# A change to a kernel

A Trainium2 kernel in raw Bass. Each change is traced through the code before it is run; then its result is given, and at the end why.

## The inputs

From the reference program:

~~~python
kernel_name = 'mk_lm_tower_d1_tok_ids1024_r4_292143'
~~~

The reference program's inputs, by name, type and shape:

~~~text
x: int32 [16, 512]
L0_tok_emb0: float32 [5000, 256]
L0_tok_emb1: float32 [5000, 64]
L0_tok_emb2: float32 [40000, 16]
L0_tok_emb3: float32 [217735, 4]
L0_tok_proj0: float32 [256, 256]
L0_tok_proj1: float32 [256, 64]
L0_tok_proj2: float32 [256, 16]
L0_tok_proj3: float32 [256, 4]
L0_attn_nu_log: float32 [256]
L0_attn_theta_log: float32 [256]
L0_attn_B_re: float32 [256, 256]
L0_attn_B_im: float32 [256, 256]
L0_attn_C_re: float32 [256, 256]
L0_attn_C_im: float32 [256, 256]
L0_attn_D_skip: float32 [256]
L0_ffn_clip_x: float32 [1]
L0_ffn_clip_down: float32 [1]
L0_ffn_w_gate: float32 [704, 256]
L0_ffn_w_up: float32 [704, 256]
L0_ffn_w_down: float32 [256, 704]
~~~

## The kernel

This version passes the check below. Parts that the changes do not touch are left out, as marked.

~~~python
from contextlib import ExitStack
import concourse.bass as bass
from concourse import mybir
F32 = mybir.dt.float32
F16 = mybir.dt.float16
BF16 = mybir.dt.bfloat16
I32 = mybir.dt.int32
ALU = mybir.AluOpType
ACT = mybir.ActivationFunctionType
AX = mybir.AxisListType
ALLMAX = bass.bass_isa.ReduceOp.max
P = 128
EPS = 1e-5
QMAX = 127.0
CUTS = (0, 5000, 10000, 50000, 267735)
ROUND = 12582912.0
B_SCALE = 16.0
TAU = 8
LOG2E = 1.4426950408889634
LN2_HI, LN2_LO = 0.693359375, -2.12194440054690583e-4
TWO_PI_HI, TWO_PI_LO = 6.28125, 1.9353071795864769e-3
EXP_C = (1 / 5040, 1 / 720, 1 / 120, 1 / 24, 1 / 6, 0.5, 1.0)
SIN_C = (1 / 362880, -1 / 5040, 1 / 120, -1 / 6)
COS_C = (-1 / 3628800, 1 / 40320, -1 / 720, 1 / 24, -0.5)
def first(n):
    return isinstance(n, int) and n == 0
def lm_tower(nc, x, tables, first_unit, proj, nu_log, theta_log, B_re, B_im, C_re, C_im, D_skip,
             clip_x, clip_down, w_gate, w_up, w_down, out, spill):
    NSEQ, T = x.shape
    D, NH, FF = proj[0].shape[0], nu_log.shape[0], w_gate.shape[0]
    NG, J = NSEQ // 4, T // TAU
    NS = NG * TAU
    NT = 2 * NS
    WID = [p.shape[1] for p in proj]
    KE = sum(WID)
    FC = -(-FF // P)
    NU = NS // 4
    HU = 11 * 512
    assert J == 64 and D == 256 and NH == 256 and sum(WID) == 340 and FF == 5 * P + 64
    with ExitStack() as ctx:
        def sb(name, shape, dt=F32):
            return ctx.enter_context(nc.sbuf_tensor(name, shape, dt))
        arena = sb("arena", [P, 52736])
        def at(start, n, dt=F32):
            v = arena[:, start:start + n]
            return v if dt == F32 else v.bitcast(dt)
        WORK = NU * HU
        Hid = at(0, WORK).rearrange("p (u c t) -> p u c t", c=11, t=512)
        Res = at(WORK - NT * D, NT * D).rearrange("p (n q d) -> p n q d", q=2, d=D)
        Bhi = at(0, 4096, F16).rearrange("p (t k m) -> p t k m", k=2, m=512)
# ... lines 51 to 56 left out
        V = at(14336, 1024).rearrange("p (c r w) -> p c r w", c=2, r=2)
# ... lines 58 to 66 left out
        PT = at(WORK + 3072, 768).rearrange("p (k d) -> p k d", k=3)
# ... lines 68 to 72 left out
        LATE = WORK + 6656
        Mask = at(LATE, 256).rearrange("p (i n) -> p i n", i=4)
        Idx = at(LATE + 256, NT, I32)
        FT = at(LATE + 320, 256).rearrange("p (c r j) -> p c r j", c=2, r=2)
# ... lines 77 to 88 left out
        WT = [at(WORK + 768 * i, 768, BF16).rearrange("p (k i) -> p k i", k=2) for i in range(2)]
        DT = at(WORK + 1536, 768, BF16).rearrange("p (c h) -> p c h", c=FC)
        Z = at(WORK + 2304, 1024).rearrange("p (i d) -> p i d", d=D)
# ... lines 92 to 98 left out
        Ring = [at(WORK + s, 512).rearrange("p (q d) -> p q d", q=2) for s in (5120, 6144, 6656, 7168)]
        Yt = [at(WORK + 512 * i, 512).rearrange("p (q d) -> p q d", q=2) for i in range(3)]
        YtOf = (Yt[0], Yt[1], Yt[0], Yt[2])
        SrowQ = Srow.rearrange("p (o d) -> p o d", o=1).to_broadcast([P, 2, D])
        assert WORK + 7680 == 52736
        idf = sb("idf", [P, P])
        idb = sb("idb", [P, P], BF16)
        RP = sb("RP", [P, 2, TAU])
        SC = sb("SC", [P, 48])
        TMP = at(WORK + 3840, 128)
        LN = at(LATE + 576, 32)
        MM = at(LATE + 640, 2 * NT).rearrange("p (i n) -> p i n", i=2)
# ... lines 111 to 113 left out
        CHK = 5
        def cols(a, n=1):
            return SC[:, a:a + n]
        ARG, E1, AMAX, AMAXA, HMAX, HMAXA = cols(0, 6), cols(6, 6), cols(12), cols(13), cols(14), cols(15)
        SIGX, SIGH = cols(16), cols(17)
        SX, INVX, SH, INVH = cols(18), cols(19), cols(20), cols(21)
        C1, S1, GAM = cols(22, 2), cols(24, 2), cols(26, 2)
        SWD, INVD = cols(28, 2), cols(30, 2)
        EPSC = cols(32)
        HM = sb("HM", [P, 5 * NU])
        SW = sb("SW", [P, 2, FC])
        INVW = sb("INVW", [P, 2, FC])
        psE = ctx.enter_context(nc.psum_tensor("psE", [P, 2, 512], F32))
        psH = ctx.enter_context(nc.psum_tensor("psH", [P, 2, D], F32))
        psX = ctx.enter_context(nc.psum_tensor("psX", [P, 2, 256], F32))
        psB = ctx.enter_context(nc.psum_tensor("psB", [P, 2, 512], F32))
        psC = ctx.enter_context(nc.psum_tensor("psC", [P, 2, 512], F32))
        JOBS = [(0, c) for c in range(5)] + [(None, 5)] + [(1, c) for c in range(5)]
        POOLED = (1, 7)
        NJ, NV = len(JOBS), len(JOBS) - len(POOLED)
        def chunk(j):
            e, c = JOBS[j]
            return 10 if c == 5 else 5 * e + c
        def made(u, j):
            return u * NV + len([i for i in range(j + 1) if i not in POOLED])
        def before(u, j, skip=()):
            for i in range(j - 3, -1, -3):
                if i not in skip:
                    return u, i
            last = [i for i in range(NJ) if i % 3 == j % 3 and i not in skip][-1]
            return None if first(u) else (u - 1, last)
        SilP = at(LATE + 512, 512)
        GateP = [psE[:, 0, :], psE[:, 1, :], psC[:, 0, :]]
        UpP = [psB[:, 0, :], psB[:, 1, :], psC[:, 1, :]]
        YP = [psH[:, :, :], psX[:, :, :]] + [q[:, 0, :].rearrange("p (q d) -> p q d", q=2) for q in (psE, psB)]
        WP = [[psE[:, k, :].bitcast(BF16) for k in range(2)],
              [q[:, :, :].rearrange("p q d -> p (q d)").bitcast(BF16) for q in (psH, psX)]]
        s = {name: ctx.enter_context(nc.semaphore(name)) for name in (
# ... lines 152 to 156 left out
            "w_scaled w_scaling w_int w_ps w_sb var2_ready sd2_ready "
            "amax amax_all x_scale zq zclip x_int xqT_ps xq gate_ps up_ps silu hidden "
            "hmax hmax_all h_scale ones_ready diag_ready srow_ps "
            "up_kept pooled hz hclip hq y_ps y_sb y_copied y_scaled y_added").split()}
        gathered = [ctx.enter_context(nc.semaphore(f"gathered{i}")) for i in range(3)]
        h1_in = [ctx.enter_context(nc.semaphore(f"h1_in{i}")) for i in range(4)]
        stored = [ctx.enter_context(nc.semaphore(f"stored{i}")) for i in range(4)]
        block = ctx.enter_context(nc.Block())
        @block.sync
        def _(sp):
# ... lines 167 to 178 left out
                sp.dma_start(Praw[:, :, k:k + w], p.rearrange("(m p) k -> p m k", p=P)).then_inc(s["proj_in"], 16)
                k += w
            for r, m in ((0, B_re), (1, B_im)):
                sp.dma_start(V[:, :, r, :], m.rearrange("(c p) d -> p c d", p=P)).then_inc(s["B_in"], 16)
            for r, m in ((0, C_re), (1, C_im)):
                sp.dma_start(Craw[:, r, :, :], m.rearrange("(m p) h -> p m h", p=P)).then_inc(s["C_in"], 16)
            sp.dma_start(Drow, D_skip.rearrange("(o n) -> o n", o=1).to_broadcast([P, D])).then_inc(s["D_in"], 16)
            def spill_steps(first, count):
                with sp.Fori(first, first + count) as n:
                    sp.wait_ge(s["h1_kept"], n + 2)
                    sp.dma_start(spill[:, bass.ds(n, 1), :],
                                 Res[:, bass.ds(n, 1), :, :].rearrange("p n q d -> p n (q d)")
                                 ).then_inc(s["spilled"], 16)
            def raw_weights(i, w, there):
                sp.dma_start(Wraw[i][:, 0:5, :], w[0:5 * P, :].rearrange("(r p) k -> p r k", p=P)).then_inc(there, 16)
                for e in range(2):
                    sp.dma_start(Wraw[i][64 * e:64 * e + 64, 5, :], w[5 * P:FF, :]).then_inc(there, 16)
            spill_steps(0, NS - 2 * TAU)
            sp.wait_ge(s["u_ps"], 2 * (NS - 5))
            sp.dma_start(Draw, w_down.rearrange("(m p) i -> p m i", p=P)).then_inc(s["wraw_in"], 16)
            raw_weights(0, w_gate, s["wraw_in"])
            spill_steps(NS - 2 * TAU, 3)
            sp.wait_ge(s["u_ps"], 2 * (NS - 2))
            raw_weights(1, w_up, s["wup_in"])
            spill_steps(NS - 2 * TAU + 3, 2 * TAU - 3)
            sp.wait_ge(s["spilled"], 16 * NS)
            sp.wait_ge(s["h_scale"], 1)
            outv = out.rearrange("(g q b) t d -> g q (b t) d", q=2, b=2).rearrange("g q (p t) d -> g t p q d", t=TAU)
            def load(n, i):
                sp.dma_start(Ring[i].rearrange("p (o q) d -> p o (q d)", o=1), spill[:, bass.ds(n, 1), :]
                             ).then_inc(h1_in[i], 16)
            for i in range(3):
                load(i, i)
            def store_steps(g, last):
                for t in range(TAU):
                    i = t % 4
                    sp.wait_ge(s["y_added"], g * TAU + (t + 1))
                    sp.dma_start(outv[g, t], Ring[i]
                                 ).then_inc(stored[i], 16)
                    if last and t + 3 >= TAU:
                        continue
                    j = (t + 3) % 4
                    if t == 0 and not isinstance(g, int):
                        sp.wait_ge(stored[j], g * 32)
                    elif t or g:
                        sp.wait_ge(stored[j], g * 32 + 16 * ((t + 3) // 4))
                    load(g * TAU + (t + 3), j)
            store_steps(0, False)
            with sp.Fori(1, NG - 1) as g:
                store_steps(g, False)
            store_steps(NG - 1, True)
            for i in range(4):
                sp.wait_ge(stored[i], 16 * NS // 4)
        @block.gpsimd
        def _(pool):
            pool.memset(idf[:, :], 0.0).then_inc(s["ident"], 1)
            pool.wait_ge(s["ident"], 1)
            pool.affine_select(out=idf[:, :], in_=idf[:, :], compare_op=ALU.not_equal, fill=1.0, base=0,
                               pattern=[[-1, P]], channel_multiplier=1).then_inc(s["ident"], 1)
            pool.wait_ge(s["ident"], 2)
            pool.tensor_copy(idb[:, :], idf[:, :]).then_inc(s["ident"], 1)
            pool.memset(EPSC, EPS).then_inc(s["ident"], 1)
            pool.memset(Emb[:, :, KE:384], 0.0).then_inc(s["filled"], 1)
            pool.memset(Car, 0.0).then_inc(s["filled"], 1)
            pool.memset(Loc[:, :, 0, :], 0.0).then_inc(s["filled"], 1)
            pool.memset(A8, 0.0).then_inc(s["filled"], 1)
            def gather(n):
                g, t = divmod(n, TAU)
                if n >= 3:
                    pool.wait_ge(s["masked"], n - 2)
                for q in range(2):
                    c = (2 * g + q) * TAU + t
                    pool.indirect_dma_start(Gat[:, n % 3, q, :], None, tables,
                                            bass.IndirectOffsetOnAxis(ap=Idx[:, c:c + 1], axis=0)
                                            ).then_inc(gathered[n % 3], 16)
            def mask(n):
                g, t = divmod(n, TAU)
                pool.wait_ge(gathered[n % 3], 32 * (n // 3 + 1))
                if n:
                    pool.wait_ge(s["emb_ps"], n)
                k = 0
                for i, w in enumerate(WID):
                    m = Mask[:, i, :].rearrange("p (g t) -> p g t", t=TAU)[:, 2 * g:2 * g + 2, t:t + 1]
                    last = pool.tensor_tensor(Emb[:, :, k:k + w], Gat[:, n % 3, :, 0:w],
                                              m.to_broadcast([P, 2, w]), ALU.mult)
                    k += w
                last.then_inc(s["masked"], 1)
            def residual(n):
                pool.wait_ge(s["x_ready"], n + 1)
                pool.tensor_tensor(Res[:, n, :, :], Xn,
                                   Drow.rearrange("p (o d) -> p o d", o=1).to_broadcast([P, 2, D]),
                                   ALU.mult).then_inc(s["skip_term"], 1)
                pool.wait_ge(s["skip_term"], n + 1)
                pool.tensor_tensor(Res[:, n, :, :], Res[:, n, :, :], Hin, ALU.add).then_inc(s["res_ready"], 1)
            pool.wait_ge(s["index_ready"], 1)
            for n in range(3):
                gather(n)
            for n in range(2):
                mask(n)
                gather(n + 3)
            mask(2)
            gather(5)
            pool.wait_ge(s["D_in"], 16)
            for n in range(NS):
                residual(n)
                if n + 3 < NS:
                    mask(n + 3)
                if n + 6 < NS:
                    gather(n + 6)
            pool.wait_ge(s["amax"], 1)
            pool.partition_all_reduce(AMAXA, AMAX, P, ALLMAX).then_inc(s["amax_all"], 1)
            def product(u, e):
                pool.wait_ge(s["up_kept"], u * 2 + (e + 1))
                h = Hid[:, u, chunk(POOLED[e]), :]
                pool.tensor_tensor(h, h, SilP, ALU.mult).then_inc(s["pooled"], 1)
            with pool.Fori(0, NU) as u:
                for e in range(2):
                    product(u, e)
            pool.wait_ge(s["hmax"], 1)
            pool.partition_all_reduce(HMAXA, HMAX, P, ALLMAX).then_inc(s["hmax_all"], 1)
            with pool.Fori(0, NG) as g:
                for t in range(TAU):
                    i = t % 4
                    pool.wait_ge(h1_in[i], g * 32 + 16 * (t // 4 + 1))
                    if t % 2:
                        pool.wait_ge(s["y_copied"], g * (TAU // 2) + (t // 2 + 1))
                        pool.tensor_tensor(YtOf[i], YtOf[i], SrowQ, ALU.mult).then_inc(s["y_scaled"], 1)
                        pool.wait_ge(s["y_scaled"], g * (TAU // 2) + (t // 2 + 1))
                    else:
                        pool.wait_ge(s["y_sb"], g * (TAU // 2) + (t // 2 + 1))
                    pool.tensor_tensor(Ring[i], Ring[i], YtOf[i], ALU.add).then_inc(s["y_added"], 1)
        @block.scalar
        def _(act):
            act.wait_ge(s["projT_ps"], 1)
            act.activation(PT[:, 0:2, :], psC[:, 0, :].rearrange("p (k d) -> p k d", k=2), ACT.Copy
                           ).then_inc(s["projT_sb"], 1)
            act.activation(TMP[:, 44:45], idf[:, 0:1], ACT.Copy).then_inc(s["h1_kept"], 1)
            act.activation(PT[0:KE - 256, 2, :], psC[0:KE - 256, 1, 0:D], ACT.Copy).then_inc(s["projT_sb"], 1)
            act.wait_ge(s["gamma_sq"], 1)
            act.activation(TMP[:, 0:2], GAM, ACT.Sqrt).then_inc(s["gamma_rt"], 1)
            def embT(n):
                act.wait_ge(s["emb_ps"], n + 1)
                if not first(n):
                    act.wait_ge(s["h_ps"], n)
                act.activation(EmbT, psE[:, :, 0:384], ACT.Copy).then_inc(s["emb_sb"], 1)
            def statistics(n):
                act.wait_ge(s["h_ps"], n + 1)
                if not first(n):
                    act.wait_ge(s["res_ready"], n)
                for q in range(2):
                    last = act.activation(Hin[:, q, :], psH[:, q, :], ACT.Copy, accum_out=LN[:, q:q + 1])
                last.then_inc(s["h_sb"], 1)
                act.wait_ge(s["h_sb"], n + 1)
                act.activation(LN[:, 2:4], LN[:, 0:2], ACT.Copy, scale=-1 / D).then_inc(s["mean1"], 1)
                act.wait_ge(s["mean1"], n + 1)
                if not first(n):
                    act.wait_ge(s["xT_ps"], n)
                for q in range(2):
                    last = act.activation(Xn[:, q, :], Hin[:, q, :], ACT.Square, bias=LN[:, 2 + q:3 + q],
                                          accum_out=LN[:, 4 + q:5 + q])
                last.then_inc(s["var_ready"], 1)
                act.wait_ge(s["var_ready"], n + 1)
                act.activation(LN[:, 6:8], LN[:, 4:6], ACT.Sqrt, scale=1 / D, bias=EPSC).then_inc(s["sd_ready"], 1)
            def normed(n):
                act.wait_ge(s["ln_ready"], n + 1)
                for q in range(2):
                    last = act.activation(Xn[:, q, :], Hin[:, q, :], ACT.Identity, scale=LN[:, 8 + q:9 + q],
                                          bias=LN[:, 10 + q:11 + q])
                last.then_inc(s["x_ready"], 1)
            def x_high(n):
                act.wait_ge(s["xT_ps"], n + 1)
                if not first(n):
                    act.wait_ge(s["u_ps"], 2 * n)
                act.activation(Xhi, psX[:, :, :], ACT.Copy).then_inc(s["x_hi"], 1)
            def put_away(n, src=Hout):
                act.wait_ge(s["h1"], n + 2)
                for q in range(2):
                    last = act.activation(Res[:, n, q, :], src[:, q, :], ACT.Copy, accum_out=LN[:, 12 + q:13 + q])
                last.then_inc(s["sum2"], 1)
                act.wait_ge(s["sum2"], n + 1)
                act.activation(NM2[:, bass.ds(n * 2, 2)], LN[:, 12:14], ACT.Copy, scale=-1 / D)
                act.activation(LN[:, 14:16], LN[:, 12:14], ACT.Copy, scale=-1 / D).then_inc(s["mean2"], 1)
                act.wait_ge(s["mean2"], n + 1)
                for q in range(2):
                    last = act.activation(Junk[q], src[:, q, :], ACT.Square, bias=LN[:, 14 + q:15 + q],
                                          accum_out=LN[:, 16 + q:17 + q])
                last.then_inc(s["h1_kept"], 1)
                act.wait_ge(s["h1_kept"], n + 2)
                act.activation(SQ2[:, bass.ds(n * 2, 2)], LN[:, 16:18], ACT.Copy).then_inc(s["stat2"], 1)
            def step(n, keeps):
                statistics(n + 2)
                embT(n + 3)
                normed(n + 2)
                if keeps:
                    put_away(n - TAU - 1)
                x_high(n + 1)
            act.wait_ge(s["ident"], 4)
            def turn(t):
                act.wait_ge(s["turned"], t + 1)
                for c in range(2):
                    for r in range(2):
                        last = act.activation(Tv[:, c, r, :], V[:, c, 1 - r, :], ACT.Copy, scale=S1[:, c:c + 1])
                last.then_inc(s["turn_terms"], 1)
            def b_high(t):
                act.wait_ge(s["BT_ps"], t + 1)
                act.activation(Bhi[:, t, :, :], psC[:, :, :], ACT.Copy).then_inc(s["B_hi"], 1)
            def turn_c(t):
                act.wait_ge(s["C_turned"], t + 1)
                for c in range(2):
                    for r in range(2):
                        last = act.activation(Tc[:, c, r, :], Ct[:, t, c, 1 - r, :], ACT.Copy, scale=S1[:, c:c + 1])
                last.then_inc(s["C_terms"], 1)
# ... lines 391 to 406 left out
            with act.Fori(0, TAU - 1) as t:
                turn_c(t)
                step(t + TAU + 1, True)
            with act.Fori(2 * TAU, NS - 3) as n:
                step(n, True)
            statistics(NS - 1)
            normed(NS - 1)
# ... lines 414 to 440 left out
            def normed2(k, i):
                if i == 0 and not first(k):
                    act.wait_ge(s["x_int"], k)
                c = k * 4 + i
                act.activation(Z[:, i, :], Res[:, 2 * k + i // 2, i % 2, :], ACT.Identity,
                               scale=A2[:, bass.ds(c, 1)], bias=B2[:, bass.ds(c, 1)]).then_inc(s["zq"], 1)
            def x_ints(k, e):
                act.wait_ge(s["xqT_ps"], k + 1)
                act.activation(Xq[e], psX[:, :, :].bitcast(BF16), ACT.Copy).then_inc(s["xq"], 1)
            def gates(u, more):
                for j, (e, c) in enumerate(JOBS):
# ... lines 452 to 455 left out
                    elif before(u, j, POOLED):
                        act.wait_ge(s["hidden"], made(*before(u, j, POOLED)))
                    act.activation(SilP if j in POOLED else Sil[j % 3], GateP[j % 3], ACT.Silu, scale=SW[:, 0, c:c + 1]
                                   ).then_inc(s["silu"], 1)
                    if j in POOLED:
                        act.wait_ge(s["up_ps"], u * NJ + (j + 1))
                        act.activation(Hid[:, u, chunk(j), :], UpP[j % 3], ACT.Copy, scale=SW[:, 1, c:c + 1]
                                       ).then_inc(s["up_kept"], 1)
                    half, i = (0, j) if j < 5 else (1, j - 6)
# ... lines 465 to 474 left out
            gates(0, 2)
            with act.Fori(1, NU - 1) as u:
                gates(u, 2)
            gates(NU - 1, 0)
            act.wait_ge(s["h_scale"], 1)
            def scaled(u, i):
                a, b = ((10, 11), (0, 5), (5, 10))[i]
                act.activation(Hid[:, u, a:b, :], Hid[:, u, a:b, :], ACT.Copy, scale=INVH).then_inc(s["hz"], 1)
            def copied(u, i):
                act.wait_ge(s["y_ps"], u * 4 + (i + 1))
                if not first(u):
                    act.wait_ge(s["y_added"], u * 4 + (i - 3))
                act.activation(YtOf[i], YP[i], ACT.Copy).then_inc(s["y_copied"], 1)
# ... lines 488 to 490 left out
            def unit(u, more):
                copied(u, 1)
                if more:
                    scaled(u + 2, 0)
                    scaled(u + 2, 1)
                copied(u, 3)
                if more:
                    scaled(u + 2, 2)
            unit(0, True)
            with act.Fori(1, NU - 2) as u:
                unit(u, True)
            for u in range(NU - 2, NU):
                unit(u, False)
        @block.vector
        def _(dve):
            links = [0]
            def link(ins):
                links[0] += 1
                ins.then_inc(s["chain"], 1)
                dve.wait_ge(s["chain"], links[0])
            def ts(*a):
                link(dve.tensor_scalar(*a))
            def tt(*a):
                link(dve.tensor_tensor(*a))
            def stt(*a):
                link(dve.scalar_tensor_tensor(*a))
            def exponential(dst, src, n):
                a, r, q = TMP[:, 0:n], TMP[:, 8:8 + n], TMP[:, 16:16 + n]
                ts(r, src, -87.0, 88.0, ALU.max, ALU.min)
                ts(a, r, LOG2E, ROUND, ALU.mult, ALU.add)
                ts(a, a, -ROUND, None, ALU.add)
# ... lines 522 to 529 left out
            dve.wait_ge(s["ids_in"], 32)
            link(dve.tensor_copy(Idf, Ids))
            for i, cut in enumerate(CUTS):
                last = dve.tensor_scalar(Ge[:, i, :], Idf, float(cut), None, ALU.is_ge)
            link(last)
            link(dve.tensor_tensor(Mask, Ge[:, 0:4, :], Ge[:, 1:5, :], ALU.subtract))
            link(dve.memset(Off, 0.0))
            for i, w in enumerate(WID):
                ts(Term, Idf, float(w // 4), float(first_unit[i] - CUTS[i] * (w // 4)), ALU.mult, ALU.add)
# ... lines 539 to 544 left out
            ts(E1[:, 4:6], E1[:, 4:6], 1.0, None, ALU.add)
            link(dve.reciprocal(SC[:, 16:18], E1[:, 4:6]))
            ts(ARG[:, 0:2], E1[:, 0:2], -1.0, None, ALU.mult)
            ts(ARG[:, 4:6], E1[:, 0:2], -2.0, None, ALU.mult)
            th, a, t, t2 = E1[:, 2:4], TMP[:, 32:34], TMP[:, 34:36], TMP[:, 36:38]
            qs, qc = TMP[:, 38:40], TMP[:, 40:42]
            xa, xr, xq = TMP[:, 0:6], TMP[:, 8:14], TMP[:, 16:22]
            dve.tensor_scalar(xr, ARG, -87.0, 88.0, ALU.max, ALU.min)
            ts(a, th, 1 / (TWO_PI_HI + TWO_PI_LO), ROUND, ALU.mult, ALU.add)
            dve.tensor_scalar(xa, xr, LOG2E, ROUND, ALU.mult, ALU.add)
# ... lines 555 to 579 left out
            dve.tensor_scalar(C1, qs, -2.0, 1.0, ALU.mult, ALU.add)
            stt(TMP[:, 24:30], xq, 1.0, xa, ALU.add, ALU.mult)
            dve.tensor_copy(RP[:, :, 0], TMP[:, 24:26])
            ts(GAM, TMP[:, 28:30], -1.0, 1.0, ALU.mult, ALU.add)
            ts(GAM, GAM, EPS, None, ALU.add)
            dve.memset(TMP[:, 30:31], 0.0).then_inc(s["gamma_sq"], 1)
            def double(re, im, q):
                dve.tensor_tensor(q, im, im, ALU.mult)
                stt(im, im, 2.0, re, ALU.mult, ALU.mult)
                ts(re, q, -2.0, 1.0, ALU.mult, ALU.add)
            double(C1, S1, qs)
            dve.wait_ge(s["gamma_rt"], 1)
            link(dve.reciprocal(TMP[:, 2:4], TMP[:, 0:2]))
            tt(TMP[:, 2:4], TMP[:, 2:4], GAM, ALU.mult)
            tt(TMP[:, 2:4], TMP[:, 2:4], TMP[:, 0:2], ALU.add)
            ts(GAM, TMP[:, 2:4], 0.5 / B_SCALE, None, ALU.mult)
            dve.wait_ge(s["B_in"], 32)
            dve.tensor_scalar(V[:, :, :, :], V[:, :, :, :], B_SCALE, None, ALU.mult).then_inc(s["turned"], 1)
# ... lines 598 to 603 left out
            LNK = 4
            def layernorm(n):
                base = [0]
                def link_ln(ins):
                    base[0] += 1
                    ins.then_inc(s["ln_chain"], 1)
                    dve.wait_ge(s["ln_chain"], n * LNK + base[0])
# ... lines 611 to 621 left out
            def x_low(n):
                dve.wait_ge(s["x_hi"], n + 1)
                dve.tensor_tensor(Xlo, psX[:, :, :], Xhi, ALU.subtract).then_inc(s["x_lo"], 1)
            def scan(n, t):
                if not (isinstance(n, int) and n < TAU) and n is not t:
                    dve.wait_ge(s["full"], n - (TAU - 1))
                for c in range(2):
                    dve.wait_ge(s["u_ps"], n * 2 + (c + 1))
                    dve.scalar_tensor_tensor(Loc[:, c, t + 1, :], Loc[:, c, t, :], RP[:, c, 0:1], psB[:, c, :],
                                             ALU.mult, ALU.add).then_inc(s["local"], 1)
                dve.wait_ge(s["local"], n * 2 + 2)
            def carries(g, c):
                base = [c * CHK]
                def link_c(ins):
                    base[0] += 1
                    ins.then_inc(s["coarse"], 1)
                    dve.wait_ge(s["coarse"], g * (2 * CHK) + base[0])
# ... lines 639 to 661 left out
            def complete(n, t, full=Full, buffers=1):
                if not first(n):
                    dve.wait_ge(s["c_ps"], (n + 1 - buffers) * 2)
                for c in range(2):
                    last = dve.scalar_tensor_tensor(full[:, c, :], Car[:, c, :, :, :].rearrange("p r b j -> p (r b j)"),
                                                    RP[:, c, t:t + 1] if isinstance(t, int) else RP[:, c, bass.ds(t, 1)],
                                                    Loc[:, c, t + 1, :], ALU.mult, ALU.add)
                last.then_inc(s["full"], 1)
            def residual(n, ps=psC, hout=Hout, buffers=1):
                dve.wait_ge(s["c_ps"], n * 2 + 2)
                dve.wait_ge(s["res_ready"], n + 1)
                dve.wait_ge(s["h1_kept"], n + 2 - buffers)
                if not first(n):
                    dve.wait_ge(s["stat1"], n)
                dve.tensor_tensor(hout, Res[:, n, :, :], ps[:, :, 0:D], ALU.add).then_inc(s["h1"], 1)
            def extremes(n, hout=Hout):
                dve.wait_ge(s["h1"], n + 2)
                dve.tensor_reduce(MM[:, 0, bass.ds(n * 2, 2)], hout, AX.X, ALU.max)
                dve.tensor_reduce(MM[:, 1, bass.ds(n * 2, 2)], hout, AX.X, ALU.min).then_inc(s["stat1"], 1)
            dve.wait_ge(s["filled"], 4)
            dve.memset(TMP[:, 0:1], 0.0).then_inc(s["h1"], 1)
            def b_low(t):
                dve.wait_ge(s["B_hi"], t + 1)
                dve.tensor_tensor(Blo[:, t, :, :], psC[:, :, :], Bhi[:, t, :, :], ALU.subtract).then_inc(s["B_lo"], 1)
            def turn(t):
                dve.wait_ge(s["turn_terms"], t + 1)
                dve.wait_ge(s["BT_ps"], t + 1)
                for c in range(2):
                    for r in range(2):
                        last = dve.scalar_tensor_tensor(V[:, c, r, :], V[:, c, r, :], C1[:, c:c + 1], Tv[:, c, r, :],
                                                        ALU.mult, ALU.subtract if r else ALU.add)
                last.then_inc(s["turned"], 1)
            def turn_c(t):
                dve.wait_ge(s["C_terms"], t + 1)
                for c in range(2):
                    for r in range(2):
                        last = dve.scalar_tensor_tensor(Ct[:, t + 1, c, r, :], Ct[:, t, c, r, :], C1[:, c:c + 1],
                                                        Tc[:, c, r, :], ALU.mult, ALU.subtract if r else ALU.add)
                last.then_inc(s["C_turned"], 1)
            def angles(m):
                k = min(m, J - 1 - m)
                for c in range(2):
                    for i, im in ((0, 1), (1, 0)):
                        last = dve.tensor_scalar(FTt[:, i, c, 0:k], FT[:, c, 1, 1:1 + k], FT[:, c, im, m:m + 1],
                                                 None, ALU.mult)
                link(last)
                for c in range(2):
                    for i in range(2):
                        last = dve.scalar_tensor_tensor(FT[:, c, i, m + 1:m + 1 + k], FT[:, c, 0, 1:1 + k],
                                                        FT[:, c, i, m:m + 1], FTt[:, i, c, 0:k], ALU.mult,
                                                        ALU.add if i else ALU.subtract)
                link(last)
            layernorm(0)
            x_low(0)
            b_low(0)
            layernorm(1)
            for t in range(TAU):
# ... lines 719 to 721 left out
                if t == 0:
                    e8re, e8im = TMP[:, 40:42], TMP[:, 42:44]
                    dve.tensor_copy(e8re, C1)
                    link(dve.tensor_copy(e8im, S1))
                    for _ in range(3):
                        double(e8re, e8im, TMP[:, 38:40])
                    dve.memset(FT[:, :, 0, 0:1], 1.0)
                    dve.memset(FT[:, :, 1, 0:1], 0.0)
                    dve.tensor_copy(FT[:, :, 0, 1], e8re)
                    link(dve.tensor_copy(FT[:, :, 1, 1], e8im))
                elif t < 6:
                    if t == 1:
                        angles(1)
                    angles(2 ** t)
                elif t == 6:
                    for a, b in ((0, 1), (1, 2), (3, 4)):
                        for c in range(2):
                            last = dve.tensor_scalar(RP[:, c, a + 1:a + 1 + b], RP[:, c, 0:b], RP[:, c, a:a + 1],
                                                     None, ALU.mult)
                        link(last)
                    for c in range(2):
                        blocks = A8[:, c, :].rearrange("p (b j) -> p b j", j=J)[:, :, 1:J]
                        last = dve.tensor_scalar(blocks, blocks, RP[:, c, TAU - 1:TAU], None, ALU.add)
                    link(last)
                scan(t, t)
                x_low(t + 1)
                if t < TAU - 1:
                    b_low(t + 1)
            def opening(g, n, reads):
                carries(g - 1, 0)
                layernorm(n + 2)
                if reads:
                    residual(n - TAU - 1)
                carries(g - 1, 1)
                x_low(n + 1)
                complete(n - TAU, 0)
                scan(n, 0)
                if reads:
                    extremes(n - TAU - 1)
            def step(n, t, more=2):
                if more > 1:
                    layernorm(n + 2)
                residual(n - TAU - 1)
                complete(n - TAU, t)
                extremes(n - TAU - 1)
                scan(n, t)
                if more:
                    x_low(n + 1)
            opening(1, TAU, False)
            turn_c(0)
            step(TAU + 1, 1)
            with dve.Fori(1, TAU - 1) as t:
                turn_c(t)
                step(t + (TAU + 1), t + 1)
            dve.wait_ge(s["C_turned"], TAU)
            with dve.Fori(2, NG - 1) as g:
                opening(g, g * TAU, True)
                with dve.Fori(1, TAU) as t:
                    step(g * TAU + t, t)
            opening(NG - 1, NS - TAU, True)
            with dve.Fori(1, TAU - 3) as t:
                step(t + (NS - TAU), t)
            dve.wait_ge(s["wraw_in"], 16 * 4)
            dve.tensor_reduce(SWD, Draw, AX.X, ALU.max, apply_absolute_value=True)
            link(dve.tensor_reduce(SW[:, 0, :], Wraw[0], AX.X, ALU.max, apply_absolute_value=True))
            step(NS - 3, TAU - 3)
            dve.wait_ge(s["wup_in"], 16 * 3)
            link(dve.tensor_reduce(SW[:, 1, :], Wraw[1], AX.X, ALU.max, apply_absolute_value=True))
            dve.tensor_scalar(SW[:, :, :], SW[:, :, :], 1 / QMAX, None, ALU.mult)
            ts(SWD, SWD, 1 / QMAX, None, ALU.mult)
            dve.reciprocal(INVW[:, :, :], SW[:, :, :])
            dve.reciprocal(INVD, SWD).then_inc(s["w_scaled"], 1)
            step(NS - 2, TAU - 2, 1)
            step(NS - 1, TAU - 1, 0)
            carries(NG - 1, 0)
            residual(NS - 1 - TAU)
            carries(NG - 1, 1)
            complete(NS - TAU, 0)
            extremes(NS - 1 - TAU)
            dve.wait_ge(s["res_ready"], NS)
            complete(NS - TAU + 1, 1, Full2, 2)
            def last_pair(t):
                n = NS - TAU + t
                residual(n, psC, Hout, 1 if t == 0 else 2)
                if t + 2 < TAU:
                    complete(n + 2, t + 2, Full, 2)
                extremes(n, Hout)
                residual(n + 1, psB, Hout2, 2)
                if t + 3 < TAU:
                    complete(n + 3, t + 3, Full2, 2)
                extremes(n + 1, Hout2)
            dve.wait_ge(s["w_scaling"], 1)
            for i in range(2):
                dve.tensor_scalar(Wint[i], Wraw[i], ROUND, -ROUND, ALU.add, ALU.add)
            dve.tensor_scalar(Dint[:, :, 0:FF], Draw, ROUND, -ROUND, ALU.add, ALU.add)
            dve.tensor_scalar(Dint[:, :, FF:FF + 64], Draw[:, :, FF - 64:FF], ROUND, -ROUND, ALU.add, ALU.add
                              ).then_inc(s["w_int"], 1)
            last_pair(0)
            last_pair(2)
            last_pair(4)
            last_pair(6)
            dve.wait_ge(s["stat1"], NS)
            dve.wait_ge(s["stat2"], NS)
            dve.tensor_scalar(V2, SQ2, 1 / D, EPS, ALU.mult, ALU.add).then_inc(s["var2_ready"], 1)
            link(dve.tensor_tensor(T2[:, 0, :], MM[:, 0, :], NM2, ALU.add))
            link(dve.scalar_tensor_tensor(T2[:, 1, :], MM[:, 1, :], -1.0, NM2, ALU.mult, ALU.subtract))
            tt(T2[:, 0, :], T2[:, 0, :], T2[:, 1, :], ALU.max)
            dve.wait_ge(s["sd2_ready"], 1)
            link(dve.reciprocal(A2, Y2))
            tt(V2, V2, A2, ALU.mult)
            tt(V2, V2, A2, ALU.mult)
            ts(V2, V2, -0.5, 1.5, ALU.mult, ALU.add)
            tt(A2, A2, V2, ALU.mult)
            tt(T2[:, 0, :], T2[:, 0, :], A2, ALU.mult)
            dve.tensor_reduce(AMAX, T2[:, 0, :], AX.X, ALU.max).then_inc(s["amax"], 1)
            dve.wait_ge(s["amax_all"], 1)
            ts(SX, AMAXA, SIGX, 1 / QMAX, ALU.mult, ALU.mult)
            link(dve.reciprocal(INVX, SX))
            ts(A2, A2, INVX, None, ALU.mult)
            tt(B2, NM2, A2, ALU.mult)
            dve.tensor_scalar(SW[:, :, :], SW[:, :, :], SX, None, ALU.mult).then_inc(s["x_scale"], 1)
            def largest(u, i):
                a, b = ((2, 5), (0, 2), (10, 11), (7, 10), (5, 7))[i]
                dve.tensor_reduce(HM[:, bass.ds(u * 5 + i, 1)], Hid[:, u, a:b, :], AX.XY, ALU.max,
                                  apply_absolute_value=True)
            def x_round(k):
                dve.wait_ge(s["zq"], k * 4 + 4)
                dve.tensor_scalar(Z, Z, QMAX, -QMAX - 1.0, ALU.min, ALU.max).then_inc(s["zclip"], 1)
                dve.wait_ge(s["zclip"], k + 1)
                if not first(k):
                    dve.wait_ge(s["xqT_ps"], k)
                dve.tensor_scalar(Xint, Z, ROUND, -ROUND, ALU.add, ALU.add).then_inc(s["x_int"], 1)
            def hidden(u, more):
                for j, (e, c) in enumerate(JOBS):
                    if j not in POOLED:
                        dve.wait_ge(s["silu"], u * NJ + (j + 1))
                        dve.wait_ge(s["up_ps"], u * NJ + (j + 1))
                        dve.scalar_tensor_tensor(Hid[:, u, chunk(j), :], UpP[j % 3], SW[:, 1, c:c + 1], Sil[j % 3],
                                                 ALU.mult, ALU.mult).then_inc(s["hidden"], 1)
                    if j == 2 and not first(u):
                        dve.wait_ge(s["pooled"], u * 2)
                        largest(u - 1, 4)
                    if j in (4, 10) and more:
                        x_round(u * 2 + (2 if j == 4 else 3))
                    if j == 5:
                        dve.wait_ge(s["hidden"], made(u, j))
                        largest(u, 0)
                    if j == 6:
                        dve.wait_ge(s["pooled"], u * 2 + 1)
                        largest(u, 1)
                    if j == 8:
                        largest(u, 2)
                    if j == 10:
                        dve.wait_ge(s["hidden"], made(u, j))
                        largest(u, 3)
            x_round(0)
            x_round(1)
            dve.wait_ge(s["spilled"], 16 * NS)
            hidden(0, True)
            with dve.Fori(1, NU - 1) as u:
                hidden(u, True)
            hidden(NU - 1, False)
            dve.wait_ge(s["pooled"], 2 * NU)
            largest(NU - 1, 4)
            link(dve.memset(Yt[0], 1.0))
            link(dve.memset(TMP[:, 0:1], 0.0))
            dve.tensor_reduce(HMAX, HM[:, :], AX.X, ALU.max).then_inc(s["hmax"], 1)
            for m in range(2):
                last = dve.tensor_scalar(Yt[1][:, 0, m * P:(m + 1) * P], idf[:, :], SWD[:, m:m + 1], None, ALU.mult)
            last.then_inc(s["diag_ready"], 1)
            dve.wait_ge(s["hmax_all"], 1)
            ts(SH, HMAXA, SIGH, 1 / QMAX, ALU.mult, ALU.mult)
            dve.wait_ge(s["srow_ps"], 1)
            dve.tensor_scalar(Srow, psH[:, 0, :], SH, None, ALU.mult)
            dve.reciprocal(INVH, SH).then_inc(s["h_scale"], 1)
            def integers(u, i, odd):
                a, b = ((10, 11), (0, 5), (5, 10))[i]
                dve.wait_ge(s["hz"], u * 3 + (i + 1))
                dve.tensor_scalar(Hid[:, u, a:b, :], Hid[:, u, a:b, :], QMAX, -QMAX - 1.0, ALU.min, ALU.max
                                  ).then_inc(s["hclip"], 1)
                dve.wait_ge(s["hclip"], u * 3 + (i + 1))
                if i == 0:
                    if isinstance(u, int) and u == 1:
                        dve.wait_ge(s["hq"], 3)
                    elif not first(u):
                        dve.wait_ge(s["y_ps"], (u - 1) * 4)
                dve.tensor_scalar(Hq[odd][:, a:b, :], Hid[:, u, a:b, :], ROUND, -ROUND, ALU.add, ALU.add
                                  ).then_inc(s["hq"], 1)
            def results(u, i):
                dve.wait_ge(s["y_ps"], u * 4 + (i + 1))
                if i > 1 or not first(u):
                    dve.wait_ge(s["y_added"], u * 4 + i - 1)
                dve.tensor_tensor(YtOf[i], YP[i], SrowQ, ALU.mult).then_inc(s["y_sb"], 1)
            def unit(u, odd):
                integers(u + 1, 0, 1 - odd)
                results(u, 0)
                integers(u + 1, 1, 1 - odd)
                results(u, 2)
                integers(u + 1, 2, 1 - odd)
            for i in range(3):
                integers(0, i, 0)
            unit(0, 0)
            with dve.Fori(0, NU // 2 - 1) as v:
                unit(v * 2 + 1, 1)
                unit(v * 2 + 2, 0)
            for i in (0, 2):
                results(NU - 1, i)
        @block.tensor
        def _(pe):
            pe.wait_ge(s["ident"], 3)
            pe.wait_ge(s["proj_in"], 64)
            for m in range(2):
                for k in range(2):
                    pe.transpose(psC[:, 0, k * D + m * P:k * D + (m + 1) * P], Praw[:, m, k * P:(k + 1) * P], idf[:, :])
                last = pe.transpose(psC[0:KE - 256, 1, m * P:(m + 1) * P], Praw[:, m, 256:KE], idf[:, :])
            last.then_inc(s["projT_ps"], 1)
            pe.wait_ge(s["C_in"], 32)
            for c in range(2):
                for r in range(2):
                    for m in range(2):
                        last = pe.transpose(psB[:, c, r * D + m * P:r * D + (m + 1) * P],
                                            Craw[:, r, m, c * P:(c + 1) * P], idf[:, :])
            last.then_inc(s["CT_ps"], 1)
            def emb(n):
                pe.wait_ge(s["masked"], n + 1)
                if not first(n):
                    pe.wait_ge(s["emb_sb"], n)
                for q in range(2):
                    for k in range(3):
                        last = pe.transpose(psE[:, q, k * P:(k + 1) * P], Emb[:, q, k * P:(k + 1) * P], idf[:, :])
                last.then_inc(s["emb_ps"], 1)
            def project(n):
                pe.wait_ge(s["emb_sb"], n + 1)
                if not first(n):
                    pe.wait_ge(s["h_sb"], n)
                for q in range(2):
                    for k in range(3):
                        w = P if k < 2 else KE - 256
                        last = pe.matmul(psH[:, q, :], EmbT[0:w, q, k * P:(k + 1) * P], PT[0:w, k, :],
                                         start=k == 0, stop=k == 2)
                last.then_inc(s["h_ps"], 1)
            def x_turned(n):
                pe.wait_ge(s["x_ready"], n + 1)
                if not first(n):
                    pe.wait_ge(s["x_lo"], n)
                for q in range(2):
                    for k in range(2):
                        last = pe.transpose(psX[:, k, q * P:(q + 1) * P], Xn[:, q, k * P:(k + 1) * P], idf[:, :])
                last.then_inc(s["xT_ps"], 1)
            def drive(n, t):
                pe.wait_ge(s["x_lo"], n + 1)
                if not first(n):
                    pe.wait_ge(s["local"], n * 2)
                for c in range(2):
                    for r in range(2):
                        m = (2 * c + r) * P
                        j = 0
                        for k in range(2):
                            for w, v in ((Bhi, Xhi), (Bhi, Xlo), (Blo, Xhi)):
                                last = pe.matmul(psB[:, c, r * D:(r + 1) * D], w[:, t, k, m:m + P], v[:, k, :],
                                                 start=j == 0, stop=j == 5)
                                j += 1
                    last.then_inc(s["u_ps"], 1)
# ... lines 985 to 1002 left out
            def b_turned(t):
                pe.wait_ge(s["turned"], t + 1)
                if not first(t):
                    pe.wait_ge(s["B_lo"], t)
                for c in range(2):
                    for r in range(2):
                        for k in range(2):
                            m = (2 * c + r) * P
                            last = pe.transpose(psC[:, k, m:m + P], V[:, c, r, k * P:(k + 1) * P], idf[:, :])
                last.then_inc(s["BT_ps"], 1)
# ... lines 1013 to 1016 left out
            def step(n, t, more, before):
                if more > 1:
                    project(n + 2)
                if more > 2:
                    emb(n + 3)
                if more:
                    x_turned(n + 1)
                if before is not None:
                    for q in range(2):
                        read_out(n - TAU - 1, before, q)
                drive(n, t)
            def first_group(t):
                project(t + 2)
                emb(t + 3)
                x_turned(t + 1)
                b_turned(t + 1)
                drive(t, t)
# ... lines 1034 to 1055 left out
            def last_outputs(ts):
                for t in ts:
                    for q in range(2):
                        read_out(t + (NS - TAU), t, q, True)
            last_outputs(range(2))
            pe.wait_ge(s["w_int"], 1)
# ... lines 1062 to 1074 left out
            def x_turned2(k):
                pe.wait_ge(s["x_int"], k + 1)
                if not first(k):
                    pe.wait_ge(s["xq"], k)
                ps = psX[:, :, :].bitcast(BF16)
                for i in range(4):
                    for h in range(2):
                        last = pe.transpose(ps[:, h, i * P:(i + 1) * P], Xint[:, i, h * P:(h + 1) * P], idb[:, :])
                last.then_inc(s["xqT_ps"], 1)
            def products(i, j, ps, done):
                e, c = JOBS[j]
                for b in (0, 1) if c == 5 else (e,):
                    p, w = (slice(64 * b, 64 * b + 64), 64) if c == 5 else (slice(0, P), P)
                    for h in range(2):
                        last = pe.matmul(ps[p, :], WT[i][:, h, c * P:c * P + w], Xq[b][:, h, :],
                                         start=h == 0, stop=h == 1)
                last.then_inc(done, 1)
            def gate(u, j):
                if j in (0, 5):
                    pe.wait_ge(s["xq"], u * 2 + (1 if j == 0 else 2))
                if before(u, j):
                    v, i = before(u, j)
                    pe.wait_ge(s["silu"], v * NJ + (i + 1))
                products(0, j, GateP[j % 3], s["gate_ps"])
            def gate_up(u, more):
                for j in range(NJ):
                    gate(u, j)
                    if before(u, j):
                        v, i = before(u, j)
                        if i in POOLED:
                            pe.wait_ge(s["up_kept"], v * 2 + (POOLED.index(i) + 1))
                        else:
                            pe.wait_ge(s["hidden"], made(v, i))
                    products(1, j, UpP[j % 3], s["up_ps"])
                    if j == 2 or (j == 8 and more):
                        x_turned2(u * 2 + (1 if j == 2 else 2))
            pe.wait_ge(s["w_sb"], 6)
            x_turned2(0)
            gate_up(0, True)
            with pe.Fori(1, NU - 1) as u:
                gate_up(u, True)
            gate_up(NU - 1, False)
            pe.wait_ge(s["diag_ready"], 1)
            pe.matmul(psH[:, 0, :], Yt[0].rearrange("p q d -> p (q d)")[:, 0:P], Yt[1][:, 0, :], start=True, stop=True
                      ).then_inc(s["srow_ps"], 1)
            def unit(u, odd):
# ... lines 1121 to 1138 left out
            unit(1, 1)
            with pe.Fori(1, NU // 2) as v:
                unit(v * 2, 0)
                unit(v * 2 + 1, 1)
def kernel(**inputs):
# ... lines 1144 to 1148 left out
    def given(name, a):
        a = np.ascontiguousarray(a)
        arrays[name] = a
        return nc.dram_tensor(name, a.shape, mybir.dt.from_np(a.dtype), kind="ExternalInput").ap()
# ... lines 1153 to 1163 left out
    out = nc.dram_tensor("out", (b, t, d), F32, kind="ExternalOutput").ap()
    spill = nc.dram_tensor("spill", (P, b * t // 256, 2 * d), F32).ap()
    lm_tower(nc, x, tables, first_unit, proj, *ssm, *ffn, out, spill)
    return run_bass_kernel_spmd(nc, [arrays], core_ids=[0]).results[0]["out"]
~~~

## The check

Each version is built for the chip and then run in the instruction-level simulator with its race detector on. The run must end, and the outputs must be finite and agree with the reference within bounds. A version can fail by a data race, a semaphore race, a deadlock, NaN or inf, wrong values, a read of memory that it has not written, or a refusal by the build. The simulator fills memory that was never written with NaN and refuses most reads of bytes that still belong to an earlier tile.

## Change 1, to the kernel above

~~~diff
--- before.py
+++ after.py
@@ -271,11 +271,13 @@
                 pool.wait_ge(s["skip_term"], n + 1)
                 pool.tensor_tensor(Res[:, n, :, :], Res[:, n, :, :], Hin, ALU.add).then_inc(s["res_ready"], 1)
             pool.wait_ge(s["index_ready"], 1)
-            for n in range(3):
+            for n in range(2):
                 gather(n)
-            for n in range(2):
-                mask(n)
-                gather(n + 3)
+            mask(0)
+            gather(2)
+            gather(3)
+            mask(1)
+            gather(4)
             mask(2)
             gather(5)
             pool.wait_ge(s["D_in"], 16)
@@ -842,8 +844,8 @@
             dve.tensor_scalar(SW[:, :, :], SW[:, :, :], SX, None, ALU.mult).then_inc(s["x_scale"], 1)
             def largest(u, i):
                 a, b = ((2, 5), (0, 2), (10, 11), (7, 10), (5, 7))[i]
-                dve.tensor_reduce(HM[:, bass.ds(u * 5 + i, 1)], Hid[:, u, a:b, :], AX.XY, ALU.max,
-                                  apply_absolute_value=True)
+                return dve.tensor_reduce(HM[:, bass.ds(u * 5 + i, 1)], Hid[:, u, a:b, :], AX.XY, ALU.max,
+                                         apply_absolute_value=True)
             def x_round(k):
                 dve.wait_ge(s["zq"], k * 4 + 4)
                 dve.tensor_scalar(Z, Z, QMAX, -QMAX - 1.0, ALU.min, ALU.max).then_inc(s["zclip"], 1)
@@ -882,10 +884,9 @@
                 hidden(u, True)
             hidden(NU - 1, False)
             dve.wait_ge(s["pooled"], 2 * NU)
-            largest(NU - 1, 4)
-            link(dve.memset(Yt[0], 1.0))
-            link(dve.memset(TMP[:, 0:1], 0.0))
+            link(largest(NU - 1, 4))
             dve.tensor_reduce(HMAX, HM[:, :], AX.X, ALU.max).then_inc(s["hmax"], 1)
+            dve.memset(Yt[0], 1.0)
             for m in range(2):
                 last = dve.tensor_scalar(Yt[1][:, 0, m * P:(m + 1) * P], idf[:, :], SWD[:, m:m + 1], None, ALU.mult)
             last.then_inc(s["diag_ready"], 1)
~~~

### Trace

1. The diff, hunk by hunk.
 - Pool prologue: the order becomes gather 0, gather 1, mask 0, gather 2, gather 3, mask 1, gather 4, mask 2, gather 5. It touches `Gat` slots 0 to 2, `Emb`, `gathered[0..2]`, `masked` and `emb_ps`.
 - `largest` now returns its `tensor_reduce`. Operands are unchanged.
 - Tail of the vector block: `largest(NU - 1, 4)` is wrapped in `link`. The linked memset of `TMP[:, 0:1]` is gone. The memset of `Yt[0]` loses its link and moves behind the `HMAX` reduce. It touches `HM`, `HMAX`, `Yt[0]`, `chain`, `hmax` and `diag_ready`.

2. Can a wait in the new prologue fail to be met? `gather(n)` has `if n >= 3: pool.wait_ge(s["masked"], n - 2)`.
 - gather(0), gather(1), gather(2): no wait.
 - mask(0): `gathered[0]` >= 32, supplied by the two DMAs of gather(0). It has no `emb_ps` wait, since n is 0. Its last product raises `masked` to 1.
 - gather(3): `masked` >= 1, supplied by mask(0), which is already issued.
 - mask(1): `gathered[1]` >= 32 from gather(1), then `emb_ps` >= 1. PE's emb(0) needs `masked` >= 1 and no later gather, so it can arrive. `masked` becomes 2.
 - gather(4): `masked` >= 2, from mask(1).
 - mask(2): `gathered[2]` >= 32 from gather(2), issued three entries earlier, and `emb_ps` >= 2. PE's emb(1) needs `masked` 2 and `emb_sb` 1, and ACT's `embT` supplies the latter without needing gather(4). `masked` becomes 3.
 - gather(5): `masked` >= 3, from mask(2).
 Each gather still precedes its mask, so no cycle is formed here.

3. Can two gathers in flight share a semaphore so that a wait is met by the wrong increments? The Trainium skill's DMA page warns that a count can be filled by another DMA's partial completions. On `gathered[0]`, gather(3) is issued only after `masked` >= 1, and mask(0) increments that only past its own wait for 32. So the values 33 to 64 come after that wait is over. `gathered[1]` has gather(4) behind `masked` >= 2, and `gathered[2]` has gather(5) behind `masked` >= 3. The two DMAs inside one gather do share a semaphore, but the wait is for the full 32, which needs both.

4. Are the bytes of a `Gat` slot safe? gather(3) overwrites slot 0, which mask(0) reads with four products. `masked` is raised on the last of them, and the wait stands before the overwrite. Could a Q7 core still be reading for an earlier product of mask(0)? Each core takes its own share of the instructions in order, and completion of the last needs all cores, so every core has finished the earlier ones. gather(2) now goes out later than before, into slot 2, which nothing reads until mask(2) after its `gathered[2]` wait. gather(3) precedes mask(1) but goes into slot 0, while mask(1) reads slot 1.

5. Steady state: the loop starts with residual(0), mask(3), gather(6). mask(3) waits for `gathered[0]` >= 64, that is, gathers 0 and 3. gather(6) waits for `masked` >= 4, from mask(3). The middle and last trips keep their formulas: at n = NS - 7, gather(NS - 1) waits for `masked` >= NS - 3, raised by mask(NS - 4) in the same trip. The prologue ends with gathers 0 to 5 and masks 0 to 2 issued, as the loop expects.

6. Next, `link(largest(NU - 1, 4))`. Does `largest` return something with `then_inc`? It returns the value of `dve.tensor_reduce`, the same kind as the one carrying `.then_inc(s["stat1"], 1)`. The other calls ignore the return. With u = NU - 1 the index is the constant 5 * NU - 1, the last column of `HM`, which has 5 * NU columns.

7. Do the chain counts stay consistent? `link` increments a Python counter, then waits for that count. All calls of `link` in print are at trace time outside `Fori`. The old tail consumed two numbers and the new one consumes one, and the following `ts(SH, ...)` takes the next number on both sides of its increment and wait. No other engine is printed waiting on `chain`.

8. Is `HM` complete when `dve.tensor_reduce(HMAX, HM[:, :], ...)` reads it? The Trainium skill's Vector page warns that the drain does not make a same-engine read-after-write safe and that a semaphore is needed. The final column is covered by its own increment followed by the wait. The other columns come from earlier reduces in the same queue: largest(NU - 1, 3) at j = 10, largest(NU - 1, 2) at j = 8, and so on. VectorE is a strict FIFO, and the wait is on the completion of an instruction behind them all, so they have finished too. The removed memsets carried the fence for the old order; the link on the reduce itself takes that over.

9. What else did the two removed waits guard? `TMP[:, 0:1]` has no printed reader after this point, so the zero is not needed. `Yt[0]` spans WORK to WORK + 512 and `Yt[1]` WORK + 512 to WORK + 1024, both over `WT[0]` and `WT[1]`, which PE reads in `products`. At j = 10 of the last unit DVE waits for `up_ps` >= NU * NJ, the last of PE's matmuls there, and PE matmuls complete in order. So both the memset and the diagonal writes follow all weight reads.

10. Is the 1.0 in `Yt[0]` there when PE multiplies? PE does `pe.wait_ge(s["diag_ready"], 1)` and then reads `Yt[0]` columns 0 to 127 and `Yt[1][:, 0, :]`. `diag_ready` is raised by the second `tensor_scalar`, two instructions behind the memset in the FIFO. Its completion implies the memset's, just as it implies that of the first diagonal half. The memset and the `tensor_scalar` outputs are disjoint, and neither reads the other.

11. Can the moved memset collide with the Pool reduction now running beside it? `partition_all_reduce(AMAXA...)` is past; the live one reads `HMAX`, column 14 of `SC`, and writes column 15. `Yt` lies in the arena, so nothing overlaps. `HMAX` itself is published by `hmax` on its own completion. Later writers of `Yt[0]`: `results(0, 0)` waits for `y_ps` >= 1 and DVE has waited for `srow_ps` before that, after PE's read of the ones.

12. Left out: PE's `unit`, and the lines defining `Gat`. The changed accesses do not alter what they see, apart from gather(2) being later, and its only printed reader waits for it.

13. Weighing: no fault was found in either place. The riskiest new access is the `HMAX` reduce reading `HM` with both memset links gone; `link(largest(NU - 1, 4))` closes it by increment and wait on the last writer in a FIFO queue. Second is the unlinked `Yt[0]` memset, closed by `last.then_inc(s["diag_ready"], 1)` behind it. The forecast is that the version should pass.

Verdict before the run: it passes the check (chance of passing: 95 in 100).

### Result

The version passed the check.

## Why change 1 passed

A near version failed with a data race:

~~~text
RaceCondition: Single-core race (core 0)
READ(HM) without proper synchronization with prior op WRITE(HM) which is DVE instruction #958, but this READ is only synchronized with DVE instructions through #957.
Prior Instruction I-3658 : DVE TensorReduce wait:S[hidden]>=72 out=[dt.float32@HM_set+38:[[40, 128], [1, 1]]] in=[dt.float32@arena_set+43008:[[52736, 128], [512, 3], [1, 512]]] op=AluOpType.max axis=AxisListType.XY apply_absolute_value=True 
Current Instruction I-3662 : DVE TensorReduce wait:S[hidden]>=72 out=[dt.float32@SC_set+14:[[48, 128], [1, 1]]] in=[dt.float32@HM_set:[[40, 128], [1, 40]]] op=AluOpType.max axis=AxisListType.X  update:S[hmax]++1
~~~

From that version to this one:

~~~diff
--- before.py
+++ after.py
@@ -845,6 +845,6 @@
             def largest(u, i):
                 a, b = ((2, 5), (0, 2), (10, 11), (7, 10), (5, 7))[i]
-                dve.tensor_reduce(HM[:, bass.ds(u * 5 + i, 1)], Hid[:, u, a:b, :], AX.XY, ALU.max,
-                                  apply_absolute_value=True)
+                return dve.tensor_reduce(HM[:, bass.ds(u * 5 + i, 1)], Hid[:, u, a:b, :], AX.XY, ALU.max,
+                                         apply_absolute_value=True)
             def x_round(k):
                 dve.wait_ge(s["zq"], k * 4 + 4)
@@ -885,6 +885,5 @@
             hidden(NU - 1, False)
             dve.wait_ge(s["pooled"], 2 * NU)
-            largest(NU - 1, 4)
-            dve.wait_ge(s["hidden"], NV * NU)
+            link(largest(NU - 1, 4))
             dve.tensor_reduce(HMAX, HM[:, :], AX.X, ALU.max).then_inc(s["hmax"], 1)
             dve.memset(Yt[0], 1.0)
~~~

The fragile place is the reduce into `HMAX`, which reads all of `HM` right behind the reduces that write its last columns on the same engine. The Trainium skill's Vector page says the DRAIN does not make such a read-after-write safe.

In the earlier kernel, `link(dve.memset(Yt[0], 1.0))` and `link(dve.memset(TMP[:, 0:1], 0.0))` stood behind `largest(NU - 1, 4)`, and their waits covered it. Now `link(largest(NU - 1, 4))` waits on the last writer itself. Since VectorE is strict FIFO, that completion covers columns 0 to 38 as well as 39.

The near version had `dve.wait_ge(s["hidden"], NV * NU)` there instead. With NV = 9 and NU = 8 that is 72, a count met by the last hidden product. The message says so: the read is synchronized through #957, while the write of `HM_set+38` is #958. Column 38 is `largest(7, 3)`, with arena offset 7 × 5632 + 7 × 512 = 43008. `largest(7, 4)`, column 39, came later still and was likewise uncovered, though the message does not name it.

The gather reordering holds because gather(3), gather(4) and gather(5) each follow the mask that frees their slot.

On a chip. No chip run of this version is shown, and a pass in the simulator leaves that open.

The trace in hindsight. The forecast was right. Step 8 decided it: it names the missing-fence hazard and closes it by the link on the last writer, plus FIFO order.

Step 2 is false in one count. It says gather(2) was "issued three entries earlier" than mask(2). Between them stand gather(3), mask(1) and gather(4), so it is four entries earlier. Nothing rested on that number. Step 9 is inexact where it puts both `Yt[0]` and `Yt[1]` over `WT[0]` and `WT[1]`: `WT[0]` ends at WORK + 768, so `Yt[0]` lies over `WT[0]` alone and only `Yt[1]` reaches into `WT[1]`. Its conclusion stands, since the wait on `up_ps` follows the reads of both.

Step 2 also relied on PE reaching emb(1) and ACT reaching embT(0), whose first calls are left out. The run settles that no hang arises there. Step 12 set PE's `unit` aside openly. The pass agrees with steps 9 and 10, that the unlinked memset of `Yt[0]` races with nothing in the simulator.

To carry over. When a linked filler instruction is removed between same-engine writes and their reader on VectorE, check that an explicit drain remains between them, or a wait that proves the last writer complete, such as one that counts an increment on the last writer or on a compute instruction behind it; a semaphore already met by an earlier instruction orders nothing after that instruction.
